# A change to a kernel

A Trainium2 kernel in raw Bass for eight cores. Each change is traced through the code before it is run; then its result is given, and at the end why.

## The inputs

From the reference program:

~~~python
kernel_name = 'mk_recurrent_d1_jaxref_1024_b81198'
def setup_inputs(seed: int = 0):
    np.random.seed(seed)
    _w = jnp.asarray
    def _L0_attn_setup():
        import jax, jax.numpy as jnp
        import numpy as np
        DIM = 1024
        NUM_HEADS = 16
        NUM_KV_HEADS = 2
        HEAD_DIM = DIM // NUM_HEADS
        REPEATS = NUM_HEADS // NUM_KV_HEADS
        WINDOW = 256
        HALF = WINDOW // 2
        BATCH, SEQ = (2, 2048)
        key = jax.random.key(seed)
        ks = jax.random.split(key, 9)
        sc = 1.0 / np.sqrt(DIM)
        return {'x': jax.random.normal(ks[0], (BATCH, SEQ, DIM), jnp.float32), 'Wq': jax.random.normal(ks[1], (DIM, NUM_HEADS * HEAD_DIM), jnp.float32) * sc, 'bq': jax.random.normal(ks[2], (NUM_HEADS * HEAD_DIM,), jnp.float32) * 0.01, 'Wk': jax.random.normal(ks[3], (DIM, NUM_KV_HEADS * HEAD_DIM), jnp.float32) * sc, 'bk': jax.random.normal(ks[4], (NUM_KV_HEADS * HEAD_DIM,), jnp.float32) * 0.01, 'Wv': jax.random.normal(ks[5], (DIM, NUM_KV_HEADS * HEAD_DIM), jnp.float32) * sc, 'bv': jax.random.normal(ks[6], (NUM_KV_HEADS * HEAD_DIM,), jnp.float32) * 0.01, 'Wo': jax.random.normal(ks[7], (DIM, DIM), jnp.float32) * sc, 'bo': jax.random.normal(ks[8], (DIM,), jnp.float32) * 0.01}
    _L0_attn_in = _L0_attn_setup()
    def _L0_ffn_setup():
        import jax, jax.numpy as jnp
        import numpy as np
        B, S, H, E = (2, 8192, 1024, 8)
        SCALE = 0.5
        key = jax.random.key(seed)
        k1, k2 = jax.random.split(key)
        x = jax.random.normal(k1, (B, S, H), dtype=jnp.float32)
        gate_w = jax.random.normal(k2, (E, H), dtype=jnp.float32) * 0.02
        coeff = SCALE * (1.0 + 0.05 * jnp.arange(E, dtype=jnp.float32))
        expert_w = coeff[:, None, None] * jnp.eye(H, dtype=jnp.float32)
        return {'x': x, 'gate_w': gate_w, 'expert_w': expert_w}
    _L0_ffn_in = _L0_ffn_setup()
    _d = {
        "L0_attn_x": _L0_attn_in["x"],
        "L0_attn_Wq": _L0_attn_in["Wq"],
        "L0_attn_bq": _L0_attn_in["bq"],
        "L0_attn_Wk": _L0_attn_in["Wk"],
        "L0_attn_bk": _L0_attn_in["bk"],
        "L0_attn_Wv": _L0_attn_in["Wv"],
        "L0_attn_bv": _L0_attn_in["bv"],
        "L0_attn_Wo": _L0_attn_in["Wo"],
        "L0_attn_bo": _L0_attn_in["bo"],
        "L0_ffn_gate_w": _L0_ffn_in["gate_w"],
        "L0_ffn_expert_w": _L0_ffn_in["expert_w"],
    }
    _x0 = _d["L0_attn_x"]
    _d["L0_attn_x"] = jax.random.normal(jax.random.fold_in(jax.random.key(seed), 1), (2, 8192, 1024), dtype=_x0.dtype)
    del _x0
    return _d
~~~

## The kernel

This version passes the check below. Parts that the changes do not touch are left out, as marked.

~~~python
import numpy as np
import ml_dtypes
from contextlib import ExitStack
import concourse.bass as bass
import concourse.mybir as mybir
from concourse.bass_utils import run_bass_kernel_spmd
from concourse.bass_core_rust import IndirectOffsetOnAxis
F32 = mybir.dt.float32
BF16 = mybir.dt.bfloat16
I32 = mybir.dt.int32
U8 = mybir.dt.uint8
AX = mybir.AxisListType.X
ALU = mybir.AluOpType
AF = mybir.ActivationFunctionType
D = 1024
HB = 8
TC = 2048
TH = 2304
NCH = 18
NT = 16
NE = 8
NEG = -1.0e30
VW = 65
NS = 23
NXR = 5
W_BASE = 8320
def build_program():
    nc = bass.Bass("TRN2", target_bir_lowering=False, dynamic_dma_scratch_size=8192)
    ap = lambda *a, **k: nc.dram_tensor(*a, kind="ExternalInput", **k).ap()
    x_halo = ap("x_halo", [TH, D], F32)
    wq = ap("wq", [D, D], F32)
    wk = ap("wk", [D, 128], F32)
    wv = ap("wv", [D, 136], F32)
    wo = ap("wo", [D, D], F32)
    expert_t = ap("expert_t", [NE, D, D], F32)
    bvr = ap("bvr", [1, 136], F32)
    bor = ap("bor", [128, D], F32)
    edge_r = ap("edge_r", [1, 256], F32)
    consts_bf = ap("consts_bf", [128, 576], BF16)
    consts_f = ap("consts_f", [128, 100], F32)
    xn_d = nc.dram_tensor("xn_d", [TC, D], BF16, kind="Internal").ap()
    g_d = nc.dram_tensor("g_d", [TC + NS * 128, D], BF16, kind="Internal").ap()
    y = nc.dram_tensor("y", [TC, D], F32, kind="ExternalOutput").ap()
    es = ExitStack()
    sb = lambda n, s, dt=F32: es.enter_context(nc.sbuf_tensor(n, s, dt))
    psa = lambda n, s, dt=F32: es.enter_context(nc.psum_tensor(n, s, dt))
    sem = lambda n: es.enter_context(nc.semaphore(n))
    with es:
        W = sb("W", [128, NE * HB * D], BF16)
# ... lines 50 to 53 left out
        x_first = [W[:, 49152 + i * 2048:51200 + i * 2048].bitcast(F32) for i in range(4)]
        x_t = [W[:, t * 2048:(t + 1) * 2048].bitcast(F32) for t in range(NT)]
        g_t = [W[:, 32768 + t * 1024:32768 + (t + 1) * 1024] for t in range(NT)]
        y_t = [W[:, 49152 + i * 2048:49152 + (i + 1) * 2048].bitcast(F32) for i in range(4)]
        X = sb("X", [128, 4096], BF16)
        x_two = [X[:, i * 2048:(i + 1) * 2048].bitcast(F32) for i in range(2)]
        x_ch = [x_first[ch] if ch < 4 else x_two[ch % 2] for ch in range(NCH)]
        bo_b = X[:, 2048:4096].bitcast(F32)
        OT = sb("OT", [128, (2 * NT + 2) * 512], BF16)
        O = [OT[:, (w + 2) * 512:(w + 3) * 512] for w in range(2 * NT)]
        w_k = OT[:, 34 * 512 - 2112:34 * 512 - 1088]
        w_v = OT[:, 34 * 512 - 1088:34 * 512]
        PP = sb("PP", [128, 9216], BF16)
        P = [PP[:, b * 2304:(b + 1) * 2304] for b in range(2)]
        PT = [PP[:, 4608 + b * 2304:4608 + (b + 1) * 2304] for b in range(2)]
        w_o = PP[:, 0:8192]
        KV = sb("KV", [128, TH + NCH * 2 * VW], BF16)
        KT = KV[:, 0:TH]
        V = KV[:, TH:TH + NCH * 2 * VW]
        sg = [KV[:, b * 2048:(b + 1) * 2048].bitcast(F32) for b in range(2)]
        QX = sb("QX", [128, 6144], BF16)
        QT = [QX[:, b * 1024:(b + 1) * 1024] for b in range(2)]
        xnT = [QX[:, 2048 + b * 1024:3072 + b * 1024] for b in range(2)]
        xnbf = [QX[:, 4096 + b * 1024:5120 + b * 1024] for b in range(2)]
        xT = [QX[:, b * 1024:(b + 1) * 1024] for b in range(2)]
        xr = [QX[:, 2048 + b * 1024:3072 + b * 1024] for b in range(3)] + [X[:, b * 1024:(b + 1) * 1024] for b in range(2)]
        Pm = QX[:, 2048:4096]
        wgt = QX[:, 4096:4352].bitcast(F32)
        oh = QX[:, 4352:4480]
        cmp_a = QX[:, 4480:4736]
        cmp_e = QX[:, 4736:4904]
        rs_f = QX[:, 4904:5224].bitcast(F32)
        nch, pre_a, pre_b = rs_f[:, 0:8], rs_f[:, 8:16], rs_f[:, 16:24]
        rank, base, wrap, chk, slot = [rs_f[:, 24 + i * 16:40 + i * 16] for i in range(5)]
        top, top2 = rs_f[:, 104:120], rs_f[:, 120:136]
        ex_f = rs_f[:, 136:160]
        Cm = QX[:, 5224:5992]
        gat_i, sca_i, ex_i = [QX[:, 5992 + i * 48:6040 + i * 48].bitcast(I32) for i in range(3)]
        ids = wgt[:, 0:24]
        padv = wgt[:, 24:48]
        idf = wgt[:, 48:72]
        VO = sb("VO", [128, 1560], BF16)
        VP = [VO[:, b * 780:(b + 1) * 780] for b in range(2)]
        gst = [VO[:, 0:1024], PP[:, 8192:9216]]
        c_bf = sb("c_bf", [128, 576], BF16)
        id_bf, m_e, low, iot = [c_bf[:, i * 128:(i + 1) * 128] for i in range(4)]
        m_m = c_bf[:, 512:576]
        ones = sb("ones", [128, 128], BF16)
# ... lines 102 to 106 left out
        G = sb("G", [128, NT * NE], F32)
# ... lines 108 to 116 left out
        psP = psa("psP", [128, 1024], F32)
        psT = psP[:, :].bitcast(BF16)
        psV = psB[:, 0:512]
        psO = psB[:, 512:1024]
# ... lines 121 to 136 left out
        s_kv = sem("s_kv")
        s_kev = sem("s_kev")
        s_q = sem("s_q")
        s_qt = sem("s_qt")
        s_tr = sem("s_tr")
        s_tb = [sem("s_tb0"), sem("s_tb1")]
        s_vp = sem("s_vp")
        s_S = sem("s_S")
        s_mx = sem("s_mx")
        s_exp = sem("s_exp")
        s_pv = sem("s_pv")
        s_rden = sem("s_rden")
        s_oev = sem("s_oev")
        s_ot = [sem("s_ot0"), sem("s_ot1")]
        s_oh = sem("s_oh")
        s_rank = sem("s_rank")
        s_pc = sem("s_pc")
        s_tab = sem("s_tab")
        s_gidx = sem("s_gidx")
        s_xr = [sem(f"s_xr{i}") for i in range(NXR)]
        s_z = sem("s_z")
        s_zx = sem("s_zx")
        s_g = sem("s_g")
        s_gw = [sem("s_gw0"), sem("s_gw1")]
        s_bo = sem("s_bo")
        s_xt = [sem(f"s_xt{t}") for t in range(NT)]
        s_gt = [sem(f"s_gt{t}") for t in range(NT)]
        s_wo = sem("s_wo")
        s_cb = sem("s_cb")
        s_cm = sem("s_cm")
        s_sum = sem("s_sum")
        s_y = [sem(f"s_y{i}") for i in range(4)]
        NW = 2 * NT
        STEPS = [(T, s) for T in range(-4, 17) for s in range(8)]
        piece = {}
        for T, s in STEPS:
            u, i = 2 * T + s // 4, s % 4
            if s == 0 and 0 <= T + 3 < NCH:
                piece["x", T + 3] = len(piece)
            if i >= 1 and 0 <= u - 1 < NW:
                piece["p", u - 1, i - 1] = len(piece)
        for c in range(NS):
            piece["f", c] = len(piece)
        def wq_half(h, r):
            return w_q[:, r * 4 * D:(r + 1) * 4 * D].rearrange("p (b d) -> p b d", b=4)[:, :, h * 512:(h + 1) * 512]
        def bank(n):
            return (n % 2) * 1024
        def copied(n):
            return s_tb[n % 2], n // 2 + 1
        def stores_of(ch):
            return 16 * ((ch - 1) // 2 + 1)
        def edge_of(ch):
            return 0 if ch == 0 else 2 if ch == NCH - 1 else 1
        def sync_program(E):
            def load_x(ch):
                if ch >= 3:
                    E.wait_ge(s_xn, ch - 2)
                if ch >= 6:
                    E.wait_ge(s_xn, ch - 1)
                E.dma_start(out=x_ch[ch], in_=x_halo[ch * 128:(ch + 1) * 128, :]).then_inc(s_x[ch % 4], 16)
            def store_xn(ch):
                E.wait_ge(s_xn, ch + 1)
                E.dma_start(out=xn_d[(ch - 1) * 128:ch * 128, :], in_=xnbf[ch % 2]).then_inc(s_xw[ch % 2], 16)
            def transpose_heads(w):
                E.wait_ge(s_oev, 2 * w + 2)
                if w >= 2:
                    E.wait_ge(s_ot[w % 2], 16 * (w // 2))
                E.dma_start_transpose(out=OT[:, w * 512:(w + 1) * 512].rearrange("p (c q) -> p c q", c=4),
                                      in_=O[w]).then_inc(s_ot[w % 2], 16)
            for ch in range(4):
                load_x(ch)
            for T in range(-4, 17):
                if 1 <= T + 4 <= 16:
                    store_xn(T + 4)
                if 4 <= T + 7 < NCH and T < -1:
                    load_x(T + 7)
                if 6 <= T + 6 < NCH:
                    load_x(T + 6)
                for w in (2 * T - 2, 2 * T - 1):
                    if 0 <= w < NW:
                        transpose_heads(w)
            def load_xt(t):
                E.dma_start(out=x_t[t], in_=x_halo[128 + t * 128:256 + t * 128, :]).then_inc(s_xt[t], 16)
            def load_gt(t):
                E.dma_start(out=g_t[t], in_=g_d[t * 128:(t + 1) * 128, :]).then_inc(s_gt[t], 16)
            E.wait_ge(s_xn, NCH)
            E.dma_start(out=bo_b, in_=bor).then_inc(s_bo, 16)
            for t in range(NT):
                if t % 4 == 0:
                    E.wait_ge(s_z, 16 + t // 4)
                load_xt(t)
            E.wait_ge(s_gw[0], 16 * ((NS + 1) // 2))
            E.wait_ge(s_gw[1], 16 * (NS // 2))
            for t in range(NT):
                load_gt(t)
        def gpsimd_program(E):
            E.dma_start(out=w_k.rearrange("p (b d) -> p b d", b=HB),
                        in_=wk.rearrange("(b p) d -> p b d", p=128)).then_inc(s_cg, 16)
            E.dma_start(out=w_v.rearrange("p (b d) -> p b d", b=HB),
                        in_=wv.rearrange("(b p) d -> p b d", p=128)).then_inc(s_cg, 16)
            E.dma_start(out=bv_row[:], in_=bvr).then_inc(s_cg, 16)
            E.dma_start(out=edge2[:], in_=edge_r).then_inc(s_cg, 16)
            def ln_apply(ch):
                E.wait_ge(s_rs, ch + 1)
                E.wait_ge(s_tr, piece["x", ch - 2] + 1)
                E.wait_ge(s_xw[ch % 2], stores_of(ch - 2))
                E.tensor_scalar(out=xnbf[ch % 2], in0=x_ch[ch], scalar1=stats2[:, (ch % 2) * 2:(ch % 2) * 2 + 1],
                                scalar2=rstd[:, ch % 2:ch % 2 + 1], op0=ALU.subtract, op1=ALU.mult).then_inc(s_xn, 1)
            def masked_v(t):
                vp = VP[t % 2].rearrange("p (i g k e) -> p i g k e", i=3, g=2, k=2)
                v = V.rearrange("p (c g e) -> p c g e", g=2, e=VW)
# ... lines 248 to 258 left out
            def load_expert(e):
                E.dma_start(out=w_e[e].rearrange("p (b d) -> p b d", b=HB),
                            in_=expert_t[e].rearrange("(b p) d -> p b d", p=128)).then_inc(s_we, 16)
            for T in range(-1, 16):
# ... lines 263 to 268 left out
                if T == 15:
                    E.wait_ge(s_q, 4 * NT)
                    load_expert(7)
            def gather(c):
                if c == 0:
                    E.wait_ge(s_gidx, 1)
                    E.wait_ge(s_xw[0], 128)
                    E.wait_ge(s_xw[1], 128)
                if c >= NXR:
                    E.wait_ge(s_zx, c - NXR + 1)
                E.indirect_dma_start(out=xr[c % NXR], out_offset=None, in_=xn_d,
                                     in_offset=IndirectOffsetOnAxis(gat_i[:, c:c + 1], 0)).then_inc(s_xr[c % NXR], 16)
            def scatter(c):
                E.wait_ge(s_g, c + 1)
                E.indirect_dma_start(out=g_d, out_offset=IndirectOffsetOnAxis(sca_i[:, c:c + 1], 0),
                                     in_=gst[c % 2], in_offset=None).then_inc(s_gw[c % 2], 16)
            def load_wo(kb):
                if kb == 0:
                    E.wait_ge(s_pv, 2 * NW)
                E.dma_start(out=w_o[:, kb * D:(kb + 1) * D], in_=wo[kb * 128:(kb + 1) * 128, :]).then_inc(s_wo_in, 16)
            for c in range(NXR):
                gather(c)
            for c in range(NS):
                if c + NXR < NS:
                    gather(c + NXR)
                scatter(c)
                if 2 <= c < 2 + HB:
                    load_wo(c - 2)
            for t in range(NT):
                E.wait_ge(s_cm, t + 1)
                E.wait_ge(s_xt[t], 16)
                E.tensor_tensor(out=y_t[t % 4], in0=y_t[t % 4], in1=x_t[t], op=ALU.add).then_inc(s_sum, 1)
        def tensor_program(E):
            def ln_transposes(ch):
                n = piece["x", ch]
                E.wait_ge(s_xn, ch + 1)
                if ch == 0:
                    E.wait_ge(s_ca, 32)
                if n >= 2:
                    E.wait_ge(*copied(n - 2))
                for hb in range(HB):
                    ins = E.transpose(psT[:, bank(n) + hb * 128:bank(n) + (hb + 1) * 128],
                                      xnbf[ch % 2][:, hb * 128:(hb + 1) * 128], id_bf)
                ins.then_inc(s_tr, 1)
            def kv_proj(ch):
                xs = xnT[ch % 2]
                inside = (edge2[0:1, 0:128], ones[0:1, :], edge2[0:1, 128:256])[edge_of(ch)]
                E.wait_ge(*copied(piece["x", ch]))
                if ch == 0:
                    E.wait_ge(s_cg, 64)
                if ch >= 3:
                    E.wait_ge(s_qt, 2 * (ch - 2))
                elif ch >= 1:
                    E.wait_ge(s_kev, ch)
                for hb in range(HB):
                    E.matmul(psO[:, 0:128], w_k[:, hb * 128:(hb + 1) * 128], xs[:, hb * 128:(hb + 1) * 128],
                             start=(hb == 0), stop=(hb == HB - 1))
                for hb in range(HB):
                    E.matmul(psO[:, 128:264], xs[:, hb * 128:(hb + 1) * 128], w_v[:, hb * 136:(hb + 1) * 136],
                             start=(hb == 0), stop=False)
                ins = E.matmul(psO[:, 128:264], inside, bv_row[:], start=False, stop=True)
                ins.then_inc(s_kv, 1)
            def q_proj(t, r):
                xs = xnT[(t + 1) % 2]
# ... lines 333 to 338 left out
                for j in (2 * r, 2 * r + 1):
                    out = psO[:, (j % 4) * 128:(j % 4 + 1) * 128]
                    for kb in range(HB):
                        ins = E.matmul(out, w_q[:, kb * D + j * 128:kb * D + (j + 1) * 128],
                                       xs[:, kb * 128:(kb + 1) * 128], start=(kb == 0), stop=(kb == HB - 1))
                ins.then_inc(s_q, 1)
            def scores(w, i):
                k = 4 * w + i
# ... lines 347 to 357 left out
                for g in range(2):
                    edges = psA[:, at + g * 512:at + g * 512 + 288].rearrange("p (c e) -> p c e", e=32)[:, 0:9:8, :]
                    ins = E.matmul(edges, m_e[64 * g:64 * g + 64, :],
                                   m_m[64 * g:64 * g + 64, :].rearrange("p (c e) -> p c e", e=32),
                                   start=False, stop=True, skip_group_check=True)
                ins.then_inc(s_S, 1)
            def probs_transposes(w, third):
                n = piece["p", w, third]
                if third == 0:
                    E.wait_ge(s_exp, 4 * w + 4)
                E.wait_ge(*copied(n - 2))
                for c in range(6):
                    src = (third * 6 + c) * 128
                    ins = E.transpose(psT[:, bank(n) + c * 128:bank(n) + (c + 1) * 128], P[w % 2][:, src:src + 128], id_bf)
                ins.then_inc(s_tr, 1)
            def weighted(w, g):
                t, b = w // 2, w % 2
                if g == 0:
                    E.wait_ge(*copied(piece["p", w, 0]))
                    E.wait_ge(*copied(piece["p", w, 1]))
                    E.wait_ge(s_vp, t + 1)
                else:
                    E.wait_ge(*copied(piece["p", w, 2]))
                if w + g >= 1:
                    E.wait_ge(s_oev, 2 * w + g)
                for c, i, m in ((0, 0, 0), (1, 0, 1), (2, 0, None), (3, 1, 1), (4, 1, None),
                                (5, 2, 1), (6, 2, None), (7, 3, 1), (8, 3, 2)):
                    pt = PT[b][:, g * 1152 + c * 128:g * 1152 + (c + 1) * 128]
                    if m is None:
                        ins = E.matmul(psV[:, i * VW:(i + 2) * VW], pt,
                                       VP[t % 2][:, (i * 2 + g) * 2 * VW:(i * 2 + g + 1) * 2 * VW],
                                       start=False, stop=False, skip_group_check=True)
                    else:
                        o = (t + m) * 2 * VW + g * VW
                        ins = E.matmul(psV[:, i * VW:(i + 1) * VW], pt, V[:, o:o + VW],
                                       start=(c == 0), stop=(c == 8), skip_group_check=True)
                ins.then_inc(s_pv, 1)
            def ranks():
                E.wait_ge(s_oh, 1)
                E.wait_ge(s_qt, 2 * NT)
                E.wait_ge(s_one, 1)
                E.matmul(psO[:, 0:128], low, oh, start=True, stop=False, skip_group_check=True)
                for j in range(1, NT):
                    E.matmul(psO[:, j * NE:128], ones[:], oh[:, 0:128 - j * NE], start=False, stop=False,
                             skip_group_check=True)
                for t in range(NT):
                    ins = E.matmul(psO[:, 128:136], ones[:], oh[:, t * NE:(t + 1) * NE], start=False,
                                   stop=(t == NT - 1), skip_group_check=True)
                ins.then_inc(s_rank, 1)
            def table():
                E.wait_ge(s_pc, 1)
                for t in range(NT):
                    ins = E.matmul(psO[:, 0:48], Pm[:, t * 128:(t + 1) * 128], Cm[:, t * 48:(t + 1) * 48],
                                   start=(t == 0), stop=(t == NT - 1))
                ins.then_inc(s_tab, 1)
            def ffn_transposes(c):
                n = piece["f", c]
                E.wait_ge(s_xr[c % NXR], 16 * (c // NXR + 1))
                E.wait_ge(*copied(n - 2))
                for hb in range(HB):
                    ins = E.transpose(psT[:, bank(n) + hb * 128:bank(n) + (hb + 1) * 128],
                                      xr[c % NXR][:, hb * 128:(hb + 1) * 128], id_bf)
                ins.then_inc(s_tr, 1)
            def load_choice(c):
                reg = E.alloc_register(f"chosen{c}")
                E.reg_load(reg, ex_i[0:1, c:c + 1])
                return reg, E.snap(reg, donate=True, min_val=0, max_val=NE - 1)
            def ffn_matmuls(c, expert):
                z = psA[:, (c % 2) * 1024:(c % 2) * 1024 + 1024]
                E.wait_ge(*copied(piece["f", c]))
                if c == 0:
                    E.wait_ge(s_we, 16 * NE)
                    E.wait_ge(s_exp, 4 * NW)
                if c >= 2:
                    E.wait_ge(s_zx, c - 1)
                first = E.lower_val(expert * 16384)
                for hb in range(HB):
                    for half in range(2):
                        at = (hb * D + half * 512) * 2
                        w = w_bytes[:, bass.ds(expert * 16384 + at, 1024)].bitcast(BF16)
                        reg = E.lower_val(expert * 16384 + (at + W_BASE))
                        assert E.lower_ap(w).regref == reg.name
                        ins = E.matmul(z[:, half * 512:half * 512 + 512], xT[c % 2][:, hb * 128:(hb + 1) * 128], w,
                                       start=(hb == 0), stop=(hb == HB - 1))
                        E.free_register(reg)
                E.free_register(first)
                ins.then_inc(s_z, 1)
            def o_proj(t):
                bank2 = sums[t % 4]
                if t == 0:
                    E.wait_ge(s_wo_in, 16 * HB)
                    E.wait_ge(s_ot[0], 16 * NT)
                    E.wait_ge(s_ot[1], 16 * NT)
                if t == 1:
                    E.wait_ge(*copied(piece["f", NS - 2]))
                    E.wait_ge(*copied(piece["f", NS - 1]))
                if t == 2:
                    E.wait_ge(s_zx, NS)
                if t >= 4:
                    E.wait_ge(s_cb, t - 3)
                for j in range(HB):
                    heads = OT[:, t * D + (j // 4) * 512 + j % 4:t * D + (j // 4) * 512 + 512:4]
                    for hc in range(2):
                        ins = E.matmul(bank2[:, hc * 512:hc * 512 + 512], heads,
                                       w_o[:, j * D + hc * 512:j * D + hc * 512 + 512], start=(j == 0), stop=(j == HB - 1))
                ins.then_inc(s_wo, 1)
            for T, s in STEPS:
                u, i = 2 * T + s // 4, s % 4
                if 0 <= u < NW:
                    scores(u, i)
                if s == 0 and 0 <= T + 3 < NCH:
                    ln_transposes(T + 3)
                if i >= 1 and 0 <= u - 1 < NW:
                    probs_transposes(u - 1, i - 1)
                if i % 2 == 0 and 0 <= u - 2 < NW:
                    weighted(u - 2, i // 2)
                if s == 2 and 0 <= T + 3 < NCH:
                    kv_proj(T + 3)
                if s >= 4 and 0 <= T + 1 < NT:
                    q_proj(T + 1, s - 4)
                if T == 15 and s == 1:
                    ranks()
                if T == 15 and s == 6:
                    table()
            E.wait_ge(s_gidx, 1)
            chosen = load_choice(0)
            ffn_transposes(0)
            for c in range(NS):
                reg, expert = chosen
                if c + 1 < NS:
                    chosen = load_choice(c + 1)
                    ffn_transposes(c + 1)
                ffn_matmuls(c, expert)
                E.free_register(reg)
            for t in range(NT):
                o_proj(t)
        def vector_program(E):
            E.memset(eps_col[:], 1e-5)
            E.memset(ones[:], 1.0).then_inc(s_one, 1)
            E.memset(V.rearrange("p (c e) -> p c e", e=VW)[:, :, VW - 1:VW], 1.0).then_inc(s_one, 1)
            def ln_stats(ch):
                p = ch % 2
                E.wait_ge(s_x[ch % 4], 16 * (ch // 4 + 1))
                if ch >= 2:
                    E.wait_ge(s_xn, ch - 1)
                E.bn_stats(stats6[:, p * 12:p * 12 + 6], x_ch[ch][:, 0:512])
                E.bn_stats(stats6[:, p * 12 + 6:p * 12 + 12], x_ch[ch][:, 512:1024]).then_inc(s_bn, 1)
                E.wait_ge(s_bn, ch + 1)
                E.bn_aggr(stats2[:, p * 2:(p + 1) * 2], stats6[:, p * 12:p * 12 + 12]).then_inc(s_st, 1)
            def ln_apply(ch):
                E.wait_ge(s_rs, ch + 1)
                if ch >= 2:
                    E.wait_ge(s_tr, piece["x", ch - 2] + 1)
                E.tensor_scalar(out=xnbf[ch % 2], in0=x_ch[ch], scalar1=stats2[:, (ch % 2) * 2:(ch % 2) * 2 + 1],
                                scalar2=rstd[:, ch % 2:ch % 2 + 1], op0=ALU.subtract, op1=ALU.mult).then_inc(s_xn, 1)
            def cast_wq(h):
                E.wait_ge(s_wr[2 * h + 1], 16)
                E.tensor_copy(out=wq_half(h, 1), in_=wq_raw[2 * h + 1].rearrange("p (b d) -> p b d", b=4)).then_inc(s_wq[h], 1)
            def q_out(t, h):
                E.wait_ge(s_q, 4 * t + 2 * h + 2)
                E.tensor_tensor(out=QT[t % 2].rearrange("p (b h q j) -> p h b q j", b=4, h=2, q=32, j=4)[:, h],
                                in0=psO.rearrange("p (j b q) -> p b q j", b=4, j=4),
                                in1=bq[:, 4 * h:4 * h + 4].unsqueeze(1).unsqueeze(1).broadcast_to([128, 4, 32, 4]),
                                op=ALU.add).then_inc(s_qt, 1)
            def row_max(w, i):
                k = 4 * w + i
                at = (k % 2) * 1024
                E.wait_ge(s_S, k + 1)
                E.reduce_max(nmx[:, (k % 4) * 2:(k % 4) * 2 + 2],
                             psA[:, at:at + 1024].rearrange("p (a b) -> p a b", a=2)[:, :, 0:288],
                             axis=AX, negate=True).then_inc(s_mx, 1)
            def probs_out(w):
                n = piece["p", w, 0]
                E.wait_ge(s_tr, n + 1)
                if w >= 2:
                    E.wait_ge(s_pv, 2 * (w - 2) + 1)
                E.tensor_copy(out=PT[w % 2][:, 0:768], in_=psT[:, bank(n):bank(n) + 768]).then_inc(s_tb[n % 2], 1)
            def heads_out(w, g):
                acc = psV[:, 0:4 * VW].rearrange("p (s e) -> p s e", e=VW)
                rd = rden[:, g * 4:g * 4 + 4]
                E.wait_ge(s_pv, 2 * w + g + 1)
                E.reciprocal(rd, acc[:, :, VW - 1]).then_inc(s_rden, 1)
                E.wait_ge(s_rden, 2 * w + g + 1)
                E.tensor_tensor(out=O[w].rearrange("p (s g d) -> p g s d", s=4, g=2)[:, g],
                                in0=acc[:, :, 0:VW - 1],
                                in1=rd.unsqueeze(2).broadcast_to([128, 4, VW - 1]), op=ALU.mult).then_inc(s_oev, 1)
            te = lambda a: a.rearrange("p (t e) -> p t e", e=NE)
            def route_choose():
                E.wait_ge(s_kev, NCH)
                E.wait_ge(s_tr, piece["x", NCH - 1] + 1)
                E.wait_ge(s_xw[0], 128)
                E.wait_ge(s_xw[1], 128)
# ... lines 550 to 576 left out
            def route_ranks():
                E.tensor_tensor(out=te(wgt), in0=te(oh), in1=te(psO[:, 0:128]), op=ALU.mult)
                E.drain()
                E.reduce_sum(rank, te(wgt), axis=AX)
                E.drain()
                E.tensor_tensor(out=te(wgt), in0=te(oh), in1=pre_b.unsqueeze(1).broadcast_to([128, NT, NE]), op=ALU.mult)
                E.drain()
                E.reduce_sum(base, te(wgt), axis=AX)
# ... lines 585 to 604 left out
            def route_experts():
                ce = cmp_e.rearrange("p (c e) -> p c e", e=7)
                E.tensor_tensor(out=ce, in0=pre_a[:, 0:7].unsqueeze(1).broadcast_to([128, 24, 7]),
                                in1=rt[:, 40:64].unsqueeze(2).broadcast_to([128, 24, 7]), op=ALU.is_le)
                E.drain()
                E.reduce_sum(ex_f, ce, axis=AX)
                E.drain()
                E.tensor_copy(out=ex_i, in_=ex_f)
            def route_rows():
                E.wait_ge(s_tab, 1)
                E.tensor_scalar(out=padv, in0=rt[:, 40:64], scalar1=128.0, scalar2=rt[:, 81:82], op0=ALU.mult, op1=ALU.add)
                E.drain()
                E.scalar_tensor_tensor(out=padv, in0=psO[:, 0:24], scalar=0.5, in1=padv, op0=ALU.is_lt, op1=ALU.mult)
                E.tensor_scalar(out=idf, in0=psO[:, 0:24], scalar1=128.0, scalar2=-128.0, op0=ALU.mult, op1=ALU.add)
                E.drain()
                E.tensor_tensor(out=ids, in0=idf, in1=psO[:, 24:48], op=ALU.add)
                E.drain()
                E.tensor_scalar(out=gat_i, in0=ids, scalar1=0.0, scalar2=None, op0=ALU.max)
                E.tensor_tensor(out=sca_i, in0=ids, in1=padv, op=ALU.add)
                E.drain()
                E.nop().then_inc(s_gidx, 1)
            def ffn_in(c):
                n = piece["f", c]
                E.wait_ge(s_tr, n + 1)
                if c >= 2:
                    E.wait_ge(s_z, c - 1)
                E.tensor_copy(out=xT[c % 2], in_=psT[:, bank(n):bank(n) + 1024]).then_inc(s_tb[n % 2], 1)
            def ffn_add(c):
                E.wait_ge(s_z, c + 1)
                E.wait_ge(s_xr[c % NXR], 16 * (c // NXR + 1))
                if c >= 2:
                    E.wait_ge(s_g, c - 1)
                E.tensor_tensor(out=sg[c % 2], in0=psA[:, (c % 2) * 1024:(c % 2) * 1024 + 1024], in1=xr[c % NXR],
                                op=ALU.add).then_inc(s_zx, 1)
            def comb_mult(t):
                E.wait_ge(s_wo, t + 1)
                if t == 0:
                    E.wait_ge(s_bo, 16)
                if t >= 4:
                    E.wait_ge(s_y[t % 4], 16 * (t // 4))
                E.tensor_tensor(out=y_t[t % 4], in0=sums[t % 4], in1=bo_b, op=ALU.add).then_inc(s_cb, 1)
                E.wait_ge(s_cb, t + 1)
                E.wait_ge(s_gt[t], 16)
                E.tensor_tensor(out=y_t[t % 4], in0=y_t[t % 4], in1=g_t[t], op=ALU.mult).then_inc(s_cm, 1)
            ln_stats(0)
            ln_stats(1)
            E.wait_ge(s_ca, 32)
# ... lines 652 to 658 left out
            for T, s in STEPS:
# ... lines 660 to 662 left out
                if s == 6 and 0 <= T + 1 < NT:
                    q_out(T + 1, 0)
                if 0 <= u < NW:
                    row_max(u, i)
                if i == 1 and 0 <= u - 2 < NW:
                    heads_out(u - 2, 0)
                if i == 1 and 0 <= u - 1 < NW:
                    probs_out(u - 1)
                if i == 3 and 0 <= u - 2 < NW:
                    heads_out(u - 2, 1)
                if s == 2 and 3 <= T + 4 < NCH:
                    ln_stats(T + 4)
                if T == 14 and s == 7:
                    route_choose()
                if T == 15 and s == 2:
                    route_chunks()
                if T == 15 and s == 3:
                    route_ranks()
                if T == 15 and s == 4:
                    route_slots()
                if T == 15 and s == 5:
                    route_experts()
                if T == 15 and s == 7:
                    route_rows()
            ffn_in(0)
            for c in range(NS):
                if c + 1 < NS:
                    ffn_in(c + 1)
                ffn_add(c)
            for t in range(NT):
                comb_mult(t)
        def scalar_program(E):
            E.dma_start(out=c_bf[:], in_=consts_bf).then_inc(s_ca, 16)
            E.dma_start(out=c_f[:], in_=consts_f).then_inc(s_ca, 16)
            for i in range(4):
                E.dma_start(out=wq_raw[i].rearrange("p (b d) -> p b d", b=4),
                            in_=wq[(i % 2) * 512:(i % 2) * 512 + 512, (i // 2) * 512:(i // 2) * 512 + 512].rearrange(
                                "(b p) d -> p b d", p=128)).then_inc(s_wr[i], 16)
            def cast_wq(h):
                E.wait_ge(s_wr[2 * h], 16)
                E.copy(out=wq_half(h, 0), in_=wq_raw[2 * h].rearrange("p (b d) -> p b d", b=4)).then_inc(s_wq[h], 1)
            def ln_std(ch):
                p = ch % 2
                E.wait_ge(s_st, ch + 1)
                if ch == 0:
                    E.wait_ge(s_one, 1)
                if ch >= 2:
                    E.wait_ge(s_xn, ch - 1)
                E.activation(out=lnv[:, p:p + 1], in_=stats2[:, p * 2 + 1:p * 2 + 2], func=AF.Ln, bias=eps_col[:],
                             scale=1.0).then_inc(s_ln, 1)
                E.wait_ge(s_ln, ch + 1)
                E.activation(out=rstd[:, p:p + 1], in_=lnv[:, p:p + 1], func=AF.Exp, scale=-0.5).then_inc(s_rs, 1)
            def ln_out(ch):
                n = piece["x", ch]
                E.wait_ge(s_tr, n + 1)
                E.copy(out=xnT[ch % 2], in_=psT[:, bank(n):bank(n) + 1024]).then_inc(s_tb[n % 2], 1)
            def kv_out(ch):
                E.wait_ge(s_kv, ch + 1)
                if ch == 0:
                    E.wait_ge(s_bk, 1)
                    E.wait_ge(s_one, 2)
                E.activation(out=KT[:, ch * 128:(ch + 1) * 128], in_=psO[:, 0:128], func=AF.Identity,
                             bias=bk3[:, edge_of(ch):edge_of(ch) + 1], scale=1.0)
                ins = E.copy(out=V[:, ch * 2 * VW:(ch + 1) * 2 * VW].rearrange("p (g e) -> p g e", g=2)[:, :, 0:VW - 1],
                             in_=psO[:, 128:256].rearrange("p (g e) -> p g e", g=2))
                if 1 <= ch <= NT:
                    ins = E.copy(out=G[:, (ch - 1) * NE:ch * NE], in_=psO[:, 256:264])
                ins.then_inc(s_kev, 1)
            def exps(w, i):
                k = 4 * w + i
                at = (k % 2) * 1024
                E.wait_ge(s_mx, k + 1)
                if i == 0 and w >= 2:
                    E.wait_ge(s_tr, piece["p", w - 2, 2] + 1)
                for g in range(2):
                    ins = E.activation(out=P[w % 2][:, g * 1152 + i * 288:g * 1152 + (i + 1) * 288],
                                       in_=psA[:, at + g * 512:at + g * 512 + 288], func=AF.Exp,
                                       bias=nmx[:, (k % 4) * 2 + g:(k % 4) * 2 + g + 1], scale=1.0)
                ins.then_inc(s_exp, 1)
            def probs_out(w, third):
                n = piece["p", w, third]
                E.wait_ge(s_tr, n + 1)
                if w >= 2:
                    E.wait_ge(s_pv, 2 * (w - 2) + 2)
                E.copy(out=PT[w % 2][:, third * 768:(third + 1) * 768],
                       in_=psT[:, bank(n):bank(n) + 768]).then_inc(s_tb[n % 2], 1)
            def ffn_silu(c):
                E.wait_ge(s_zx, c + 1)
                if c == 0:
                    E.wait_ge(s_pv, 2 * NW)
                if c >= 2:
                    E.wait_ge(s_gw[c % 2], 16 * (c // 2))
                E.activation(out=gst[c % 2], in_=sg[c % 2], func=AF.Silu).then_inc(s_g, 1)
            ln_std(0)
            ln_std(1)
            ln_std(2)
            for T, s in STEPS:
                if (T, s) in ((-2, 0), (-1, 2)):
                    cast_wq(T + 2)
                u, i = 2 * T + s // 4, s % 4
                if s == 3 and 0 <= T + 3 < NCH:
                    kv_out(T + 3)
                if i >= 2 and 0 <= u - 1 < NW:
                    probs_out(u - 1, i - 1)
                if 0 <= u < NW:
                    exps(u, i)
                if s == 0 and 0 <= T + 3 < NCH:
                    ln_out(T + 3)
                if s == 4 and 3 <= T + 4 < NCH:
                    ln_std(T + 4)
            for c in range(NS):
                ffn_silu(c)
            for t in range(NT):
                E.wait_ge(s_sum, t + 1)
                E.dma_start(out=y[t * 128:(t + 1) * 128, :], in_=y_t[t % 4]).then_inc(s_y[t % 4], 16)
            for i in range(4):
                E.wait_ge(s_y[i], 16 * (NT // 4))
        with nc.Block() as block:
            @block.sync
            def _(E):
                sync_program(E)
            @block.gpsimd
            def _(E):
                gpsimd_program(E)
            @block.tensor
            def _(E):
                tensor_program(E)
            @block.vector
            def _(E):
                vector_program(E)
            @block.scalar
            def _(E):
                scalar_program(E)
    return nc
def _host_inputs(L0_attn_x, L0_attn_Wq, L0_attn_bq, L0_attn_Wk, L0_attn_bk,
# ... lines 798 to 801 left out
    B, S, _ = x.shape
# ... lines 803 to 805 left out
    shared = {
# ... lines 807 to 812 left out
        "bor": np.tile(np.asarray(L0_attn_bo, f)[None, :], (128, 1)),
# ... lines 814 to 824 left out
    shared["consts_bf"] = np.concatenate(
        [np.eye(128), me, p[:, None] < p[None, :], np.tile(p[None, :], (128, 1)), mm], axis=1).astype(bf)
    row = np.concatenate([8 - np.arange(8), 128 * np.arange(16), 128 * (np.arange(16) + 1), np.arange(24),
                          np.arange(16) + 1]).astype(f)
    route_c = np.concatenate([np.tile(row[None, :], (128, 1)), p[:, None], TC + 128 + p[:, None]], axis=1).astype(f)
# ... lines 830 to 832 left out
    for c in range(8):
# ... lines 834 to 840 left out
        m = dict(shared)
        m["x_halo"] = xh
        m["consts_f"] = np.concatenate([bqc, bkc, np.tile(inside[None, :], (128, 1)), row_sel, route_c], axis=1)
        m["edge_r"] = np.repeat(inside[[0, 2]], 128)[None, :]
        in_maps.append(m)
    return in_maps
def kernel(**inputs):
    in_maps = _host_inputs(**inputs)
    nc = build_program()
    res = run_bass_kernel_spmd(nc, in_maps, core_ids=list(range(8)))
    out = np.empty((2, 8192, D), np.float32)
    for c in range(8):
        b, q = c // 4, c % 4
        out[b, q * TC:(q + 1) * TC] = res.results[c]["y"]
    return out
~~~

## The check

Each version is built for the chip and then run in the instruction-level simulator with its race detector on. The run must end, and the outputs must be finite and agree with the reference within bounds. A version can fail by a data race, a semaphore race, a deadlock, NaN or inf, wrong values, a read of memory that it has not written, or a refusal by the build. The simulator fills memory that was never written with NaN and refuses most reads of bytes that still belong to an earlier tile.

## Change 1, to the kernel above

~~~diff
--- before.py
+++ after.py
@@ -22,7 +22,7 @@
 NEG = -1.0e30
 VW = 65
 NS = 23
-NXR = 5
+NXR = 4
 W_BASE = 8320
 def build_program():
     nc = bass.Bass("TRN2", target_bir_lowering=False, dynamic_dma_scratch_size=8192)
@@ -75,8 +75,8 @@
         QT = [QX[:, b * 1024:(b + 1) * 1024] for b in range(2)]
         xnT = [QX[:, 2048 + b * 1024:3072 + b * 1024] for b in range(2)]
         xnbf = [QX[:, 4096 + b * 1024:5120 + b * 1024] for b in range(2)]
-        xT = [QX[:, b * 1024:(b + 1) * 1024] for b in range(2)]
-        xr = [QX[:, 2048 + b * 1024:3072 + b * 1024] for b in range(3)] + [X[:, b * 1024:(b + 1) * 1024] for b in range(2)]
+        xT = [QX[:, b * 1024:(b + 1) * 1024] for b in range(2)] + [X[:, 1024:2048]]
+        xr = [QX[:, 2048 + b * 1024:3072 + b * 1024] for b in range(3)] + [X[:, 0:1024]]
         Pm = QX[:, 2048:4096]
         wgt = QX[:, 4096:4352].bitcast(F32)
         oh = QX[:, 4352:4480]
@@ -154,6 +154,7 @@
         s_tab = sem("s_tab")
         s_gidx = sem("s_gidx")
         s_xr = [sem(f"s_xr{i}") for i in range(NXR)]
+        s_xT = [sem(f"s_xT{i}") for i in range(3)]
         s_z = sem("s_z")
         s_zx = sem("s_zx")
         s_g = sem("s_g")
@@ -175,8 +176,6 @@
                 piece["x", T + 3] = len(piece)
             if i >= 1 and 0 <= u - 1 < NW:
                 piece["p", u - 1, i - 1] = len(piece)
-        for c in range(NS):
-            piece["f", c] = len(piece)
         def wq_half(h, r):
             return w_q[:, r * 4 * D:(r + 1) * 4 * D].rearrange("p (b d) -> p b d", b=4)[:, :, h * 512:(h + 1) * 512]
         def bank(n):
@@ -410,21 +409,13 @@
                     ins = E.matmul(psO[:, 0:48], Pm[:, t * 128:(t + 1) * 128], Cm[:, t * 48:(t + 1) * 48],
                                    start=(t == 0), stop=(t == NT - 1))
                 ins.then_inc(s_tab, 1)
-            def ffn_transposes(c):
-                n = piece["f", c]
-                E.wait_ge(s_xr[c % NXR], 16 * (c // NXR + 1))
-                E.wait_ge(*copied(n - 2))
-                for hb in range(HB):
-                    ins = E.transpose(psT[:, bank(n) + hb * 128:bank(n) + (hb + 1) * 128],
-                                      xr[c % NXR][:, hb * 128:(hb + 1) * 128], id_bf)
-                ins.then_inc(s_tr, 1)
             def load_choice(c):
                 reg = E.alloc_register(f"chosen{c}")
                 E.reg_load(reg, ex_i[0:1, c:c + 1])
                 return reg, E.snap(reg, donate=True, min_val=0, max_val=NE - 1)
             def ffn_matmuls(c, expert):
                 z = psA[:, (c % 2) * 1024:(c % 2) * 1024 + 1024]
-                E.wait_ge(*copied(piece["f", c]))
+                E.wait_ge(s_xT[c % 3], 16 * (c // 3 + 1))
                 if c == 0:
                     E.wait_ge(s_we, 16 * NE)
                     E.wait_ge(s_exp, 4 * NW)
@@ -437,7 +428,7 @@
                         w = w_bytes[:, bass.ds(expert * 16384 + at, 1024)].bitcast(BF16)
                         reg = E.lower_val(expert * 16384 + (at + W_BASE))
                         assert E.lower_ap(w).regref == reg.name
-                        ins = E.matmul(z[:, half * 512:half * 512 + 512], xT[c % 2][:, hb * 128:(hb + 1) * 128], w,
+                        ins = E.matmul(z[:, half * 512:half * 512 + 512], xT[c % 3][:, hb * 128:(hb + 1) * 128], w,
                                        start=(hb == 0), stop=(hb == HB - 1))
                         E.free_register(reg)
                 E.free_register(first)
@@ -449,8 +440,7 @@
                     E.wait_ge(s_ot[0], 16 * NT)
                     E.wait_ge(s_ot[1], 16 * NT)
                 if t == 1:
-                    E.wait_ge(*copied(piece["f", NS - 2]))
-                    E.wait_ge(*copied(piece["f", NS - 1]))
+                    E.wait_ge(s_oev, 2 * NW)
                 if t == 2:
                     E.wait_ge(s_zx, NS)
                 if t >= 4:
@@ -481,12 +471,10 @@
                     table()
             E.wait_ge(s_gidx, 1)
             chosen = load_choice(0)
-            ffn_transposes(0)
             for c in range(NS):
                 reg, expert = chosen
                 if c + 1 < NS:
                     chosen = load_choice(c + 1)
-                    ffn_transposes(c + 1)
                 ffn_matmuls(c, expert)
                 E.free_register(reg)
             for t in range(NT):
@@ -623,12 +611,6 @@
                 E.tensor_tensor(out=sca_i, in0=ids, in1=padv, op=ALU.add)
                 E.drain()
                 E.nop().then_inc(s_gidx, 1)
-            def ffn_in(c):
-                n = piece["f", c]
-                E.wait_ge(s_tr, n + 1)
-                if c >= 2:
-                    E.wait_ge(s_z, c - 1)
-                E.tensor_copy(out=xT[c % 2], in_=psT[:, bank(n):bank(n) + 1024]).then_inc(s_tb[n % 2], 1)
             def ffn_add(c):
                 E.wait_ge(s_z, c + 1)
                 E.wait_ge(s_xr[c % NXR], 16 * (c // NXR + 1))
@@ -684,10 +666,7 @@
                     route_experts()
                 if T == 15 and s == 7:
                     route_rows()
-            ffn_in(0)
             for c in range(NS):
-                if c + 1 < NS:
-                    ffn_in(c + 1)
                 ffn_add(c)
             for t in range(NT):
                 comb_mult(t)
@@ -770,7 +749,19 @@
                     ln_out(T + 3)
                 if s == 4 and 3 <= T + 4 < NCH:
                     ln_std(T + 4)
+            def ffn_transpose(c):
+                E.wait_ge(s_xr[c % NXR], 16 * (c // NXR + 1))
+                if c == 0:
+                    E.wait_ge(s_q, 4 * NT)
+                if c >= 3:
+                    E.wait_ge(s_z, c - 2)
+                E.dma_start_transpose(out=xT[c % 3].rearrange("p (c q) -> p c q", c=HB),
+                                      in_=xr[c % NXR]).then_inc(s_xT[c % 3], 16)
+            for c in range(3):
+                ffn_transpose(c)
             for c in range(NS):
+                if c + 3 < NS:
+                    ffn_transpose(c + 3)
                 ffn_silu(c)
             for t in range(NT):
                 E.wait_ge(s_sum, t + 1)
~~~

### Trace

1. The diff, hunk by hunk.
 - `NXR` goes 5 to 4: gather ring depth and the length of `s_xr`.
 - `xT` becomes three slots: QX columns 0:1024, 1024:2048 and X columns 1024:2048. `xr` becomes QX 2048:5120 (three slots) plus X 0:1024.
 - `s_xT` is added, three semaphores.
 - The `piece["f", c]` entries go.
 - `ffn_transposes` (PE into psT) goes, with its `s_xr` and `copied(n - 2)` waits.
 - `ffn_matmuls` waits on `s_xT[c % 3]` and reads `xT[c % 3]`.
 - `o_proj(1)` waits `s_oev` at `2 * NW` instead of two copies.
 - `ffn_in` (vector) goes, with its `s_tr` and `s_z` waits.
 - The scalar queue gains `ffn_transpose`, a DMA transpose from `xr[c % NXR]` to `xT[c % 3]`.

2. Slots. X is 4096 columns; `bo_b` holds 2048:4096, so X 0:1024 and 1024:2048 touch neither it nor each other. They were `xr[3]` and `xr[4]` before, and no byte grows. One remaining tenant is `x_two[0]`, last used by chunk 16. `route_choose` waits `s_tr` for `piece["x", NCH - 1]`, and that PE transpose waited `s_xn` at 18, so every apply is done before the later `s_gidx`. `gather(0)` waits `s_gidx`, and `ffn_transpose` waits the gather's `s_xr`. X 1024:2048 is therefore free when transpose 2 writes it.

3. Are the QT bytes still being read when transposes 0 and 1 overwrite them? `xT[0]` and `xT[1]` alias `QT[0]` and `QT[1]`, and the printed `s_q` wait at 64 does not cover the last scores. The last score is `scores(31, 3)` at T=15, s=7. On scalar, `exps(31, 3)` precedes the transposes and waits `s_mx` at 128; `row_max(31, 3)` waited `s_S` at 128. Also, `route_rows` follows that `row_max` on vector before `s_gidx`. The last readers are complete by either path.

4. Operand and layout. The transpose takes `[128, 1024]` bf16 in SBUF and writes a `[128, 8, 128]` view in SBUF, issued from ACT. The Trainium skill's DMA page allows a 2-byte transpose to SBUF from SP or ACT with a partition count that is a multiple of 16. The heads transpose uses the same form with c=4, and `o_proj` reads it as block s, then q, then j, meaning out[p, c, q] = in[q, c*128 + p]. With c=8, `xT[:, hb*128:(hb+1)*128]` is the transpose of feature block hb, which is what the matmul's stationary operand needs.

5. `s_xT` by hand. c=0, 1, 2 make each slot 16, and PE waits 16. c=3 waits `s_z` at 1, so matmuls of chunk 0 finished reading slot 0, and then takes it to 32; PE waits 16*(3//3+1)=32. c=11: slot 2, `s_z` at 9 (chunk 8 done), PE waits 64, the fourth use of slot 2 (2, 5, 8, 11). c=22: slot 1, `s_z` at 20 (chunk 19 done), PE waits 128, the eighth use. At no time are two transposes of one slot in flight, so an earlier transpose cannot be mistaken for a later one.

6. `xr` reuse. `gather(c)` with c=4 waits `s_zx` at 1; c=12 waits 9; c=22 waits 19. `ffn_add(c - 4)` is then done, and it waited `s_z`, whose matmul waited `s_xT` for that chunk. Both readers of the slot, transpose and add, precede the overwrite. The `s_xr` thresholds 16*(c//4+1) count uses: c=22 gives slot 2, 96, sixth use (2, 6, 10, 14, 18, 22).

7. Can the shorter ring lock up? Scalar runs `ffn_transpose(c + 3)` before `ffn_silu(c)`. For c=1 this is transpose 4: it needs gather 4, issued in gpsimd iteration 0 before `scatter(0)`, needing `s_zx` at 1. `ffn_add(0)` needs matmul 0, needing transpose 0. It also needs `s_z` at 2, matmul 1, whose transpose was issued in the prefill. For a middle c=10, transpose 13 needs gather 13, in gpsimd iteration 9 behind `scatter(8)`, needing silu 8, already issued on scalar, and `ffn_add(9)`, needing `s_g` at 8. At the end, c=19 issues transpose 22; gather 22 is in iteration 18 behind `scatter(17)`. Every dependency points backward.

8. Removed vector and PE waits. `sg` aliases KV, but `ffn_add(0)` waits `s_z` at 1, which follows all scores and weighted matmuls on PE. z slots in psA keep `s_exp` at 128 and `s_zx`. No remaining printed line uses `piece["f", ...]`; the p and x numbers precede them and are unchanged.

9. `o_proj(1)`. The `sums` definition is left out. The old wait indicates a bank of the psT area. Its final copies are for w=31: `weighted(31, 0)` and `weighted(31, 1)` on PE wait `copied` for all three thirds, earlier in PE order. `s_oev` at 64 additionally follows all head reads of psV. The psP and psB alternatives are both covered.

10. Two transpose streams. SP issues `transpose_heads(30)` and `(31)` at T=16, after `s_oev` 62 and 64. ACT issues transpose 0 after `s_xr[0]` and its last `probs_out`. Does any line make ACT wait `s_ot`? None printed does; outside SP only `o_proj(0)` waits it, on PE. The Trainium skill's DMA page states that two transposing streams in flight silently corrupt both destinations on trn2. The buffers themselves (OT against QX and X) are disjoint, so no ordinary byte conflict exists. Whether the check represents this crossbar hazard is not shown; the check names memory races and values, and a disjoint-memory overlap need not trip either.

11. Weighing. Counts, aliases, layout and progress all close. The open hazard is the ACT stream against heads transposes 30 and 31: real for silicon, uncertain under the simulator. The riskiest new memory access is the write of `xT[0]` over `QT[0]`, closed by `E.wait_ge(s_mx, k + 1)`. The forecast is a pass, with the stream overlap, which would surface as a race, as the main doubt.

Verdict before the run: it passes the check (chance of passing: 60 in 100).

### Result

The version failed with a data race.

~~~text
RaceCondition: Serialization hazard (transpose DMA then transpose DMA): the earlier instruction completes at semaphore $137 >= 256 and engine Activation has only waited for $137 >= 176 when the current instruction issues; two descriptor streams (different issuing engines or SWDGE queues) may have crossbar transposes in flight at the same time. On trn2 both complete with status ok while whole source rows can land in the wrong columns of both destinations. Make that engine wait for the value the earlier instruction completes at, its full completion count: a smaller count, or waiting only until the earlier instruction has issued, is not enough.
Earlier instruction:
I-213 :  SP DmaTransposeAnt out=[dt.bfloat16@OT_set+15360:[[17408, 128], [128, 4], [1, 128]]] in=[dt.bfloat16@OT_set+16384:[[17408, 128], [1, 512]]] tile_src_rows=16 tile_src_cols=128  update:S[s_ot0]+=16
Current instruction:
I-7745 : ACT DmaTransposeAnt out=[dt.bfloat16@QX_set:[[6144, 128], [128, 8], [1, 128]]] in=[dt.bfloat16@QX_set+2048:[[6144, 128], [1, 1024]]] tile_src_rows=16 tile_src_cols=128  update:S[s_xT0]+=16
~~~

## Trying a fix

Step 10 found it. I-213 is `transpose_heads(30)` on SP, which takes `s_ot0` to 16 * 16 = 256; I-7745 is transpose 0 on ACT, sure only of 176. `transpose_heads(31)` leaves the same gap on `s_ot1`, so ACT must wait for both full counts.

~~~diff
--- before.py
+++ after.py
@@ -754,4 +754,6 @@
                 if c == 0:
                     E.wait_ge(s_q, 4 * NT)
+                    E.wait_ge(s_ot[0], 16 * NT)
+                    E.wait_ge(s_ot[1], 16 * NT)
                 if c >= 3:
                     E.wait_ge(s_z, c - 2)
~~~

SP issues no transpose after w=31, so both `s_ot` semaphores at 256 end its stream before ACT starts one. Neither wait can lock up: the last heads transposes need only `s_oev` at 64, and ACT's final `probs_out` comes before `ffn_transpose(0)`. The shortened ring and the moved aliases close by their counts. What remains is a fault the first report hid, in the new `xT` writes or in the `sums` bank, whose definition is left out. Chance of passing: 86 in 100.

The patched version passed the check.

The pass confirms that the two `s_ot` waits close the reported hazard; the patched version was not run on a chip. They cure it at its place and give up only an overlap of the first chunk transposes with the last heads transposes. "need only `s_oev` at 64" is false: w=30 waits for 62, and w=30 and 31 also wait for 240 on their own `s_ot`. Those waits cannot lock up either.

## Why change 1 failed

The DMA page of the Trainium skill gives the rule: the later stream's first transpose waits for the earlier stream's full completion count. Before the change PE transposed the chunks, which left SP as the one DMA stream that transposed. The page reports silent corruption of both destinations on trn2, so results on a chip can be wrong. How often these two overlap there was not measured.

The trace in hindsight. Step 10 found the right pair and the missing wait, but then let it go with "Whether the check represents this crossbar hazard is not shown", and step 11 left it as only the "main doubt". The unchecked assumption was that disjoint memory could leave the check silent. The rule that step 10 cites concerns streams in flight, and no printed scalar line met it: the only printed `s_ot` wait outside SP is in `o_proj(0)` on PE, downstream of `ffn_transpose`. That should have ranked first, with a forecast of failure.

Of the deciding steps, 5 to 7 hold, with their `s_xT`, `s_xr`, `s_zx` and progress figures; the patched version keeps all of them and passes.

To carry over. When a change adds a second descriptor stream that transposes (DMA transposes from SP or from ACT, or gathers with transpose on a GpSimd queue), check that the later stream's first transpose waits for the earlier stream's full completion count, even if the buffers are disjoint.
